# A change to a kernel

A Trainium2 kernel in raw Bass for eight cores. Each change is traced through the code before it is run; then its result is given, and at the end why.

## The inputs

From the reference program:

~~~python
kernel_name = 'mk_hybrid_d1_jaxref_r8_d144c7'
~~~

The reference program's inputs, by name, type and shape, before any split over the cores:

~~~text
L0_attn_a_x: float32 [4, 1024, 128]
L0_attn_a_ln1_w: float32 [128]
L0_attn_a_ln1_b: float32 [128]
L0_attn_a_ln2_w: float32 [128]
L0_attn_a_ln2_b: float32 [128]
L0_attn_a_time_decay: float32 [128]
L0_attn_a_time_first: float32 [128]
L0_attn_a_tmk: float32 [128]
L0_attn_a_tmv: float32 [128]
L0_attn_a_tmr: float32 [128]
L0_attn_a_att_kw: float32 [128, 128]
L0_attn_a_att_vw: float32 [128, 128]
L0_attn_a_att_rw: float32 [128, 128]
L0_attn_a_att_ow: float32 [128, 128]
L0_attn_a_f_tmk: float32 [128]
L0_attn_a_f_tmr: float32 [128]
L0_attn_a_f_kw: float32 [512, 128]
L0_attn_a_f_rw: float32 [128, 128]
L0_attn_a_f_vw: float32 [128, 512]
L0_attn_b_Wq: float32 [128, 128]
L0_attn_b_bq: float32 [128]
L0_attn_b_Wk: float32 [128, 128]
L0_attn_b_bk: float32 [128]
L0_attn_b_Wv: float32 [128, 128]
L0_attn_b_bv: float32 [128]
L0_attn_b_Wo: float32 [128, 128]
L0_attn_b_bo: float32 [128]
L0_attn_b_gamma: float32 [128]
L0_attn_b_beta: float32 [128]
L0_attn_b_rel_bias: float32 [16, 32, 32]
L0_ffn_gate: float32 [128, 8]
L0_ffn_W1: float32 [8, 128, 256]
L0_ffn_b1: float32 [8, 256]
L0_ffn_W2: float32 [8, 256, 128]
L0_ffn_b2: float32 [8, 128]
~~~

## The kernel

This version passes the check below. Parts that the changes do not touch are left out, as marked.

~~~python
from contextlib import ExitStack
from dataclasses import dataclass
import itertools
import numpy as np
import concourse.bass as bass
from concourse import mybir
F32 = mybir.dt.float32
BF16 = mybir.dt.bfloat16
F32R = mybir.dt.float32r
ALU = mybir.AluOpType
ACT = mybir.ActivationFunctionType
AX = mybir.AxisListType
P = 128
CORES = 8
B, T, C = 4, 1024, 128
PER_BATCH = CORES // B
NOWN = T // PER_BATCH
SLOTS = NOWN // P
TC = 256
NT = T // TC
CH = 512
NB = T // P
FB = 4
E, HB = 8, 2
NH, D = 16, 8
HG = 4
S = 32
SW = 20
EPS = 1e-5
NEG = -1.0e30
TERMS = 6
QK_ROWS = TERMS * D
REL0 = QK_ROWS
MASK0 = REL0 + 3 * SW
MAX0 = MASK0 + 2
MAX_PARTS = 2
ROWS = MAX0 + MAX_PARTS
KEY_ROWS = 64
VW = D + 1
# ... lines 40 to 44 left out
HALVES = 2
HQ, HS = NOWN // HALVES, SLOTS // HALVES
GROUPS = [(half, g) for half in range(HALVES) for g in range(HG)]
def banks_for_maxima(half):
    first = [[(j, slot, 0, CH, 0, False)] for j in range(HG) for slot in range(HS)] if half else []
# ... lines 50 to 52 left out
def packs_of_scores(half):
    pairs = [[[[(j, kb + i, 0, HQ, i * HQ) for i in range(2)] for j in (j0, j0 + 1)] for j0 in range(0, HG, 2)]
             for kb in range(0, 4 * half + 2, 2)]
    last = [[[(j, 4 * half + 2 + i, P, P, (j % 2) * HQ + i * P) for j in (j0, j0 + 1) for i in range(2)]
# ... lines 57 to 62 left out
PACKED = {
    "first": [("centre", P), ("mean", P), ("vecs", 22)],
# ... lines 65 to 68 left out
    "rel": [("rel", NH * S), ("grid_own", NOWN)],
# ... lines 70 to 72 left out
(LN1W, LN1B, LN2W, LN2B, DECAY, FIRST, TMK, TMV, TMR, FTMK, FTMR, GAM, BET, BO, BQ, BK,
 BV, C_EPS, C_EPS2, C_ONE) = range(20)
def build(nc, x, w, out):
    with ExitStack() as ctx:
        def sb(name, shape, dt=F32):
            return ctx.enter_context(nc.sbuf_tensor(name, shape, dt))
# ... lines 79 to 83 left out
        with ExitStack() as room:
            def product(name, shape):
                return room.enter_context(nc.sbuf_tensor(name, shape, F32R))
            HG_HI, HG_LO = (product(name, [P, NHG, HB, CH]) for name in ("gated_hi", "gated_lo"))
# ... lines 88 to 95 left out
        under_own = sb("under_own_gated", [P, 2 * NHG * HB * TC])
        X = sb("X", [P, T])
        XP = sb("XP", [P, T])
        H = sb("H", [P, T + 1])
        cst, at_col = {}, {}
        for group, fields in PACKED.items():
            if group == "rel":
# ... lines 103 to 120 left out
        WIDE_BUFS = [(RS[1][:].rearrange("p a n -> p (a n)"), *(t[:].rearrange("p a n -> p (a n)").unsqueeze(1)
# ... lines 122 to 127 left out
        HGT, R = [work[:, i] for i in (0, 1)], [work[:, i] for i in (2, 3)]
        OWN_HGT, OWN_R = ([work[:, j, i, :].rearrange("p (k n) -> p k n", k=HB) for i in range(2)] for j in (2, 3))
        QL = sb("QL", [P, HG, HG, NOWN], BF16)
        QU = sb("QU", [P, HG, HG, HQ], BF16)
        KK = sb("KK", [P, HG, HG, T], BF16)
        VS = sb("VS", [P, HG, VG + 32])
        def words(ap):
            return ap.bitcast(F32) if ap.dtype != F32 else ap
        space = [[under_gated[:, :], GATED_WORDS, 0],
                 [work[:].rearrange("p a b c -> p (a b c)"), 4 * HB * CH, 0],
                 [words(KK[:].rearrange("p a b c -> p (a b c)")), HG * HG * T // 2, 0],
                 [words(QU[:].rearrange("p a b c -> p (a b c)")), HG * HG * NOWN // 4, 0],
                 [words(QL[:].rearrange("p a b c -> p (a b c)")), HG * HG * NOWN // 2, 0],
                 [VS[:].rearrange("p a b -> p (a b)"), HG * (VG + 32), 0]]
        def cut(where, n):
            ap, size, used = space[where]
            assert used + n <= size, (where, used, n, size)
            space[where][2] += n
            return ap[:, used:used + n]
        GATED, WORK, IN_KK, IN_QU, IN_QL, IN_VS = range(6)
        w1_raw = cut(IN_QL, E * HB * P).rearrange("p (e n) -> p e n", e=E)
        w2_raw = cut(IN_QL, E * HB * P).rearrange("p (e k n) -> p e k n", e=E, k=HB)
        REL_WORDS = 3 * NOWN // 2
        REL3 = [under_own[:, g * REL_WORDS:(g + 1) * REL_WORDS].bitcast(BF16).rearrange("p (a n) -> p a n", a=3)
                for g in range(HG)]
        c_rel = cut(IN_QU, NH * S + NOWN)
        rel, grid = c_rel[:, 0:NH * S], c_rel[:, NH * S:]
        RF = [cut(IN_QU, NOWN), cut(IN_QU, NOWN), rel, grid]
        H2 = cut(IN_VS, T + 1)
        LN2_BUFS = (under_h[:, T // 2:T // 2 + TC], under_h[:, T + T // 2:T + T // 2 + TC].unsqueeze(1),
                    under_h[:, T + T // 2 + TC:2 * T].unsqueeze(1), under_h[:, T // 2 + TC:T])
        block = ctx.enter_context(nc.Block())
        def vec(i):
            return at_col["vecs"][:, i:i + 1]
        def tile(t, c, first=0):
            return t[:, first + c * TC:first + (c + 1) * TC]
# ... lines 164 to 169 left out
        def load_packed(e, g):
            rows = S if g == "rel" else P
            dst = c_rel[0:S] if g == "rel" else cst[g][:, :]
            e.dma_start(dst, w[g][0:rows]).then_inc(s_c[g], 16)
        class Norm:
            def __init__(self, tag, n, src, dst, src_ready, banks, twice=False, affine=None, keep=None,
# ... lines 176 to 180 left out
                self.n, self.src, self.dst, self.src_ready, self.banks = n, src, dst, src_ready, banks
# ... lines 182 to 197 left out
            def pe_centre(self, e, c):
# ... lines 199 to 204 left out
                if self.own_first:
                    ps, blocks = (t.rearrange("p (a two n) -> p a two n", two=2, n=P) for t in (self.cent_ps(c), self.src(c)))
                    for side in range(2):
                        for k, part in enumerate(("centre_even", "centre_odd")):
                            m = e.matmul(ps[:, :, side, :], at_col[part], blocks[:, :, (side + k) % 2, :], start=(k == 0),
# ... lines 210 to 223 left out
            def act_scale(self, e, c):
# ... lines 225 to 229 left out
                if self.twice:
                    ins = e.activation(logs[:, 0, :], self.var_ps(c), ACT.Ln, scale=1.0 + EPS, bias=vec(C_EPS2))
                else:
                    ins = e.activation(logs[:, 0, :], self.var_ps(c), ACT.Ln, bias=vec(C_EPS))
                if self.keep:
                    ins = e.activation(logs[:, 1, :], self.var_ps(c), ACT.Ln, bias=vec(C_EPS))
# ... lines 236 to 238 left out
            def dve(self, e, c):
                e.wait_ge(self.scaled, self.base + c + 1)
                dst = self.dst(c)
                _, _, factors, plain = self.bufs[c % self.nb]
                if self.affine:
                    dst = plain
# ... lines 245 to 250 left out
            def act_affine(self, e, c):
                e.wait_ge(self.normed, self.base + c + 1)
                e.activation(self.dst(c), self.bufs[c % self.nb][3], ACT.Identity, scale=vec(self.affine[0]),
                             bias=vec(self.affine[1])).then_inc(self.affined, 1)
# ... lines 255 to 270 left out
        class TimeMix:
# ... lines 272 to 280 left out
            WM = cut(IN_KK, 6 * P).rearrange("p (m h n) -> p m h n", m=3, h=2)
# ... lines 282 to 297 left out
            def dve_prepare(self, e):
# ... lines 299 to 301 left out
                e.wait_ge(s_c["first"], 16)
# ... lines 303 to 307 left out
                for m in range(3):
                    e.tensor_scalar(self.WM[:, m, 0, :], kvr[:, m, :], vec(TMK + m), None, ALU.mult)
                    last = e.tensor_scalar(self.WM[:, m, 1, :], kvr[:, m, :], mix1[:, m:m + 1], None, ALU.mult)
                last.then_inc(self.weights, 1)
            def act_prepare(self, e):
                e.activation(small[:, 7:8], vec(DECAY), ACT.Exp).then_inc(self.decay, 1)
                e.wait_ge(self.decay, 1)
                e.activation(negw, small[:, 7:8], ACT.Copy, scale=-1.0).then_inc(self.decay, 1)
            def pe_kvr(self, e, c):
# ... lines 317 to 326 left out
                for m, ps in enumerate((self.k(c), self.v(c), self.r_ps)):
                    for half, src in enumerate((self.hi(H, c), self.lo(H, c))):
                        last = e.matmul(ps, self.WM[:, m, half, :], src, start=(half == 0), stop=(half == 1),
                                        skip_group_check=True)
                last.then_inc(self.kvr, 1)
# ... lines 332 to 340 left out
            def dve_exponents(self, e, c):
# ... lines 342 to 347 left out
                e.tensor_tensor_scan(self.hi(self.PPC, c), negw.to_broadcast([P, TC]), self.k(c),
                                     self.PPC[:, c * TC:c * TC + 1], ALU.add, ALU.max).then_inc(self.max, 1)
# ... lines 350 to 352 left out
                e.scalar_tensor_tensor(out=self.PM[c % 2], in0=self.k(c), scalar=u, in1=self.lo(self.PPC, c),
                                       op0=ALU.add, op1=ALU.max).then_inc(self.pm, 1)
# ... lines 355 to 358 left out
                e.scalar_tensor_tensor(out=ea[:, 3, :], in0=self.k(c), scalar=u, in1=self.PM[c % 2],
                                       op0=ALU.add, op1=ALU.subtract).then_inc(self.expo, 1)
            def pool_exponent(self, e, c):
                e.wait_ge(self.pm, c + 1)
                e.tensor_tensor(self.EA[c % 2][:, 2, :], self.lo(self.PPC, c), self.PM[c % 2],
                                ALU.subtract).then_inc(self.expo_pool, 1)
# ... lines 365 to 368 left out
            def dve_scans(self, e, c):
                ex = self.EA[c % 2]
                e.wait_ge(self.exped, c + 1)
                e.tensor_tensor(self.EV[c % 2], ex[:, 1, :], self.v(c), ALU.mult).then_inc(self.ev, 1)
                if c:
                    e.wait_ge(self.bb, c)
                e.tensor_tensor_scan(self.hi(self.BBC, c), ex[:, 0, :], ex[:, 1, :], self.BBC[:, c * TC:c * TC + 1],
                                     ALU.mult, ALU.add).then_inc(self.bb, 1)
# ... lines 377 to 379 left out
                e.tensor_tensor_scan(self.hi(self.AAC, c), ex[:, 0, :], self.EV[c % 2], self.AAC[:, c * TC:c * TC + 1],
                                     ALU.mult, ALU.add).then_inc(self.aa, 1)
                e.tensor_tensor(self.NV[c % 2], ex[:, 3, :], self.v(c), ALU.mult).then_inc(self.nv, 1)
            def pool_sums(self, e, c):
# ... lines 384 to 387 left out
                e.tensor_tensor(self.G3[c % 2], ex[:, 2, :], self.lo(self.BBC, c), ALU.mult).then_inc(self.den0, 1)
                e.wait_ge(self.den0, c + 1)
                e.tensor_tensor(self.G3[c % 2], self.G3[c % 2], ex[:, 3, :], ALU.add).then_inc(self.den, 1)
                e.wait_ge(self.aa, c + 1)
                e.tensor_tensor(self.G1[c % 2], ex[:, 2, :], self.lo(self.AAC, c), ALU.mult).then_inc(self.g, 1)
            def dve_den(self, e, c):
                e.wait_ge(self.sig, c + 1)
                e.wait_ge(self.den, c + 1)
                e.scalar_tensor_tensor(out=self.G3[c % 2], in0=self.SG[c % 2][:, 0, :], scalar=1.0, in1=self.G3[c % 2],
                                       op0=ALU.add, op1=ALU.mult).then_inc(self.num, 1)
                e.wait_ge(self.g, c + 1)
                e.wait_ge(self.nv, c + 1)
                e.tensor_tensor(self.NV[c % 2], self.NV[c % 2], self.G1[c % 2], ALU.add).then_inc(self.num, 1)
                e.wait_ge(self.num, 2 * c + 2)
                e.tensor_tensor(self.NV[c % 2], self.NV[c % 2], self.SG[c % 2][:, 1, :], ALU.mult).then_inc(self.numa, 1)
# ... lines 403 to 409 left out
            def dve_rw(self, e, c):
                e.wait_ge(self.inv, c + 1)
                e.wait_ge(self.numa, c + 1)
                e.tensor_tensor(self.G1[c % 2], self.NV[c % 2], self.RC[c % 2], ALU.mult).then_inc(self.rw, 1)
# ... lines 414 to 420 left out
            def dve_add(self, e, c):
                e.wait_ge(self.out, c + 1)
                e.tensor_tensor(tile(XP, c), self.o_ps, tile(XP, c), ALU.add).then_inc(self.added, 1)
        class ChannelMix:
# ... lines 425 to 437 left out
            def dve_prepare(self, e, _):
                e.wait_ge(s_c["cm"], 16)
                e.tensor_scalar(self.WR[:, 0, :], at_col["f_rw"], vec(FTMR), None, ALU.mult)
                e.tensor_scalar(self.WR[:, 1, :], at_col["f_rw"], mix1[:, 4:5], None, ALU.mult).then_inc(self.weights, 1)
            def dve_mix(self, e, c):
# ... lines 443 to 445 left out
                e.tensor_scalar(self.TK[c % 2], tile(H2, c), mix1[:, 3:4], None, ALU.mult).then_inc(self.tk, 1)
                e.wait_ge(self.tk, c + 1)
                e.scalar_tensor_tensor(out=self.XK[c % 2], in0=tile(H2, c, 1), scalar=vec(FTMK), in1=self.TK[c % 2],
                                       op0=ALU.mult, op1=ALU.add).then_inc(self.xk, 1)
            def pe_r(self, e, c):
                ln2.wait_done(e, c + 1)
                if c == 0:
                    e.wait_ge(self.weights, 1)
                    e.wait_ge(rel_read, HG)
# ... lines 455 to 475 left out
            def act_sigmoid(self, e, c):
# ... lines 477 to 485 left out
                e.activation(self.LG[c % 2], sg[:, 0, :], ACT.Ln, bias=vec(C_ONE)).then_inc(self.logged, 1)
                e.wait_ge(self.logged, c + 1)
                e.activation(self.LG[c % 2], self.LG[c % 2], ACT.Exp, scale=-1.0).then_inc(self.inv, 1)
            def dve_square(self, e, c):
                r = self.RL[c % 2][:, 0:2, :]
                e.wait_ge(self.relu, c + 1)
                e.tensor_tensor(r, r, r, ALU.mult).then_inc(self.sq_dve, 1)
            def pool_square(self, e, c):
                r = self.RL[c % 2][:, 2:4, :]
                e.wait_ge(self.relu, c + 1)
                e.tensor_tensor(r, r, r, ALU.mult).then_inc(self.sq_pool, 1)
            def pool_residual(self, e, c):
                e.wait_ge(tm.added, c + 1)
                e.tensor_tensor(tile(X, c), tile(X, c), tile(XP, c), ALU.add).then_inc(self.xs, 1)
# ... lines 500 to 511 left out
            def pool_sigmoid(self, e, c):
                t = self.SG[c % 2][:, 1, :]
                e.wait_ge(self.inv, c + 1)
                e.tensor_tensor(t, t, self.LG[c % 2], ALU.mult).then_inc(self.gate, 1)
            def dve_finish(self, e, c):
# ... lines 517 to 519 left out
                e.tensor_tensor(kv, self.o_ps, sigmoid, ALU.mult).then_inc(self.kv, 1)
                e.wait_ge(self.kv, c + 1)
                e.wait_ge(self.xs, c + 1)
                e.tensor_tensor(tile(X, c), kv, tile(X, c), ALU.add).then_inc(self.xa, 1)
# ... lines 524 to 533 left out
        class Experts:
# ... lines 535 to 568 left out
            def pe_logits(self, e, c):
# ... lines 570 to 573 left out
                if self is f1 and c == 2:
                    e.wait_ge(self.turned_s, self.q0 + 1)
# ... lines 576 to 583 left out
            def dve_gates(self, e, i):
# ... lines 585 to 589 left out
                AT, GATED = (gate_small[:, i:i + 2, 0:nb * E].rearrange("p k (b e) -> p k b e", e=E)
                             for i in (5, 7))
                top, first, diff, ratio, both = (gate_m[:, i, 0:nb] for i in (0, 1, 2, 3, 4))
# ... lines 593 to 617 left out
                elif part == 2:
                    e.wait_ge(self.expd, self.q0 + q + 1)
# ... lines 620 to 640 left out
            def pe_turn(self, e, q):
                e.wait_ge(self.parts, self.q0 + q + 1)
# ... lines 643 to 648 left out
            def dve_turned(self, e, q):
                e.wait_ge(self.turned, self.q0 + q + 1)
                e.tensor_copy(self.gates(q), self.turn_ps[q][:, 0:self.width]).then_inc(self.turned_s, 1)
            def pe_z(self, e, s):
# ... lines 653 to 662 left out
                ps = self.z_ps[s % 2]
# ... lines 664 to 669 left out
            def pe_spread(self, e, s):
                q, ex = divmod(s, E)
                e.wait_ge(self.turned_s, self.q0 + q + 1)
# ... lines 673 to 676 left out
            def act_relu(self, e, s):
# ... lines 678 to 681 left out
                for k in range(HB):
                    ins = e.activation(self.room.r[s % 2][:, k, :], self.z_ps[s % 2][:, k, :], ACT.Relu,
                                       bias=at_col["b1"][:, ex * HB + k:ex * HB + k + 1])
                ins.then_inc(self.relu, 1)
            def dve_gate(self, e, s):
# ... lines 687 to 691 left out
                e.tensor_tensor(self.room.gated[s % 2], self.room.r[s % 2],
                                self.g_ps.unsqueeze(1).to_broadcast([P, HB, self.width]), ALU.mult).then_inc(self.gated, 1)
# ... lines 694 to 703 left out
            def hid_lo_part(self, e, s, made):
                e.wait_ge(self.hid_hi, self.s0 + s + 1)
                e.tensor_tensor(self.room.lo[:, s % NHG], self.room.gated[s % 2], self.room.hi[:, s % NHG].bitcast(F32),
                                ALU.subtract).then_inc(made, 1)
# ... lines 708 to 713 left out
            def pe_y_hi(self, e, s):
# ... lines 715 to 720 left out
                if self is f1 and s < E and ex % HALF == 0:
# ... lines 722 to 733 left out
            def dve_add(self, e, q):
                xc = self.x[:, q * self.width:(q + 1) * self.width]
                e.wait_ge(self.y, self.s0 + (q + 1) * E)
                e.tensor_tensor(xc, self.y_ps(q), xc, ALU.add).then_inc(self.added, 1)
# ... lines 738 to 745 left out
        def dve_weights_lo(e, i):
            raw, hi, lo = weight_parts[i]
            e.wait_ge(w_hi, i + 1)
            e.tensor_tensor(lo, raw, hi.bitcast(F32), ALU.subtract).then_inc((w1_split, w2_split)[i // 2], 1)
        def dve_b2(e, _):
# ... lines 751 to 758 left out
            for k in range(2):
                step(e.scalar_tensor_tensor(out=b2t[:, :], in0=b2p[:, :], scalar=at_col["b2_at"][:, k:k + 1],
                                            in1=(full, b2t[:, :])[k], op0=ALU.mult, op1=ALU.add))
                step(e.tensor_copy(b2p[:, :], b2t[:, :]))
        rel_mm, rel_read = sem("rel_product"), sem("rel_copied")
        rel_chain, rel_done = sem("rel_chain"), sem("rel_parts")
        rel_bank = (6, 7, 5, 6)
        def pe_rel(e, g):
            if g == 0:
                e.wait_ge(s_c["rel"], 16)
            if g == 3:
                e.wait_ge(rel_read, 1)
            e.matmul(bank[rel_bank[g]], rel[0:S, g * P:(g + 1) * P], grid[0:S, :], start=True, stop=True).then_inc(rel_mm, 1)
        def act_rel(e, g):
            e.wait_ge(rel_mm, g + 1 if g < 2 else HG)
            e.activation(RF[g], bank[rel_bank[g]], ACT.Copy, scale=GRID_SCALE).then_inc(rel_read, 1)
        def pool_rel(e, n):
            g, i = divmod(n, 4)
            f, p3 = RF[g], REL3[g]
            if n == 0:
                e.wait_ge(f1.parts, 2)
            if i == 0:
                e.wait_ge(rel_read, g + 1)
                e.tensor_scalar(p3[:, 0, :], f, 1.0, 1.0, ALU.mult, ALU.mult).then_inc(rel_chain, 1)
                return
            e.wait_ge(rel_chain, 3 * g + i)
            if i == 1:
                e.tensor_tensor(f, f, p3[:, 0, :], ALU.subtract).then_inc(rel_chain, 1)
            elif i == 2:
                e.tensor_scalar(p3[:, 1, :], f, 1.0, 1.0, ALU.mult, ALU.mult).then_inc(rel_chain, 1)
            else:
                e.tensor_tensor(p3[:, 2, :], f, p3[:, 1, :], ALU.subtract).then_inc(rel_done, 1)
# ... lines 791 to 799 left out
        NM = [cut_work(HS * HG).rearrange("p (s j) -> p s j", s=HS) for _ in range(2)]
        NU = [cut_work(HS * HG).rearrange("p (s j) -> p s j", s=HS) for _ in range(2)]
        NMAX = MAX_PARTS * HG
        N3 = [cut_work(HS * NMAX // 2, BF16).rearrange("p (s r) -> p s r", s=HS) for _ in range(2)]
        MXT = [cut_work(HQ // 2, BF16) for _ in range(2)]
        RCP = [cut_work(HS * HG).rearrange("p (s j) -> p s j", s=HS) for _ in range(2)]
        in_h = [[under_h[:, T * i + q * CH:T * i + (q + 1) * CH] for i in range(2)] for q in range(HALVES)]
        K3 = [[a[:, 0:CH // 2].bitcast(BF16), a[:, CH // 2:].bitcast(BF16), b[:, 0:CH // 2].bitcast(BF16)] for a, b in in_h]
        ATT = [b[:, CH // 2:].rearrange("p (s c) -> p s c", s=HS) for _, b in in_h]
        Q3 = [cst[g][:, 0:3 * HQ // 2].bitcast(BF16).rearrange("p (a n) -> p a n", a=3) for g in ("tm", "cm")]
        XO, HO = XP[:, 0:NOWN], XP[:, NOWN:T]
        KF = XP[:, 0:CH]
        QF = [HO[:, (1 - h) * HQ:(2 - h) * HQ] for h in range(HALVES)]
        OS = [X[:, i * CH:i * CH + HQ] for i in range(2)]
        ATTT = H[:, 0:NOWN]
        a_names = ("own_x", "k_mm", "k_hi", "k_split", "q_mm", "q_f32", "q_split", "vs", "prep", "v_mm", "q0_ld", "q_ld", "q1_ld", "q2_ld",
                   "k_ld", "u_ld", "rel_ld", "u_rel_ld", "key_rows", "mask_rows", "ready", "free", "n3", "n3c", "mxt", "scores", "exps", "pv",
                   "os", "rc", "att_done", "bqs", "rel0_ld", "k_f32", "k_split_2", "q_split_2")
        A = {n: sem(f"at_{n}") for n in a_names}
# ... lines 819 to 825 left out
        entry = {3: [("centre", 1)], 5: [("variance", 1)], 8: [("norm", 1)], 9: [("values", 0)], 11: [("keys", 1)],
                 13: [("queries", 1)], 14: [("values", 1)], 17: [("bias", 0)]}
        events, made, late_maxima = [], [0], []
        def make_pieces(upto):
            while made[0] < min(upto, len(pieces)):
                n = made[0]
                events.extend((kind, 0, arg) for kind, arg in entry.get(n, ()))
# ... lines 833 to 872 left out
        RINGED = ("piece", "max", "keys", "queries", "bias", "turn_out", "turn_att", "proj")
# ... lines 874 to 879 left out
        last_ring = max(no for kind, _, _, no in numbered if kind in ("piece", "max"))
        bank_of = [RING[no % len(RING)] if no <= last_ring else LATE_BANK for no in range(n)]
        last_in_bank = {i: max(no for no in range(n) if bank_of[no] == i) for i in RING}
        body = 1 + max(i for i, ev in enumerate(numbered) if ev[0] == "scores")
        tails = {name: [ev for ev in numbered[body:] if ev[0] in kinds] for name, kinds in (
            ("pe", ("pv", "turn_out", "turn_att", "proj")), ("dve", ("turn_out", "turn_att", "proj")), ("act", ("copy_out",)))}
        by_act = ('max', 'keys', 'queries')
        ringed = [ev for ev in numbered if ev[0] in RINGED]
# ... lines 888 to 894 stand in the diff
        unit_no = {unit: n for n, unit in enumerate(UNITS)}
        PVB = bank[1]
        s_ps = (pair[1], pair[3])
# ... lines 898 to 905 stand in the diff
            e.wait_ge(w2_split, 2)
            keys = KK[REL0:REL0 + KEY_ROWS, :, :, :].rearrange("p a b n -> p (a b) n")
            e.dma_start(keys, w["key_rows"].unsqueeze(1).to_broadcast([KEY_ROWS, NH, T])).then_inc(A["key_rows"], 16)
            mask_rows(e, QL, 0, NOWN, A["mask_rows"])
            for g in range(HG - 1):
                sp_lower_bias(e, g)
        def sp_lower_bias(e, g):
# ... lines 913 to 921 stand in the diff
            e.activation(bqs, vec(BQ), ACT.Copy, scale=SCALE).then_inc(A["bqs"], 1)
        def pool_attention_early(e):
            ln3.wait_normed(e, NT)
            e.memset(VS[:, :, VG:VG + 32], 0.0)
            e.memset(VS[:, :, 0:VG].rearrange("p g (k w) -> p g k w", w=VW)[:, :, :, D:VW], 1.0).then_inc(A["prep"], 1)
        own = at_col["own"]
        other_x = cut_work(NOWN).rearrange("p (s n) -> p s n", n=P)
        def pool_own_x(e):
            e.wait_ge(f1.added, 2)
            d, two = (t.rearrange(r, n=P, **k) for t, r, k in (
                (XO, "p (s n) -> p s n", {}), (X[:, :], "p (s two n) -> p s two n", {"two": 2})))
            e.tensor_scalar(d, two[:, :, 0, :], own[:, 0:1], 1.0, ALU.mult, ALU.mult).then_inc(A["own_x"], 1)
            e.tensor_scalar(other_x, two[:, :, 1, :], own[:, 1:2], 1.0, ALU.mult, ALU.mult).then_inc(A["own_x"], 1)
            e.wait_ge(A["own_x"], 2)
            e.tensor_tensor(d, d, other_x, ALU.add).then_inc(A["own_x"], 1)
        wq = at_col["wqkv"].rearrange("p (m n) -> p m n", m=3)
        def pe_keys(e, h, ps=k_first, made=A["k_mm"]):
            if h == 0:
                e.wait_ge(s_c["at"], 16)
            ln4.wait_done(e, h + 1)
            e.matmul(ps, wq[:, 1, :], H[:, h * CH:(h + 1) * CH], start=True, stop=True).then_inc(made, 1)
        def act_keys(e, h, ps=k_first, made=(A["k_mm"], 1)):
            e.wait_ge(*made)
# ... lines 945 to 963 stand in the diff
            e.wait_ge(split, 2)
            e.tensor_tensor(k3[2], KF, k3[1], ALU.subtract).then_inc(split, 1)
        def pe_queries(e, h, ps=q_first, made=A["q_mm"]):
            ln4.wait_done(e, h + 1)
            own_h = H[:, h * CH:(h + 1) * CH].rearrange("p (s two n) -> p s two n", two=2, n=P)[:, :, 0, :]
            e.matmul(ps[:, 0:HQ], wq[:, 0, :], own_h, start=True, stop=True).then_inc(made, 1)
        def act_queries(e, h, ps=q_first, made=(A["q_mm"], 1)):
            if h == 0:
                e.wait_ge(A["bqs"], 1)
# ... lines 973 to 994 stand in the diff
            for i in range(NB // HALVES):
                b = h * NB // HALVES + i
                m = e.matmul(PVB[:, i * P:(i + 1) * P], H[:, b * P:(b + 1) * P], wq[:, 2, :],
                             start=True, stop=True, skip_group_check=True)
            m.then_inc(A["v_mm"], 1)
        def act_values(e, h):
            e.wait_ge(A["prep"], 1)
            e.wait_ge(A["v_mm"], h + 1)
            for i in range(NB // HALVES):
                b = h * NB // HALVES + i
                dst = VS[:, :, b * HG * VW:(b + 1) * HG * VW].rearrange("p g (j w) -> p g j w", w=VW)[:, :, :, 0:D]
                src = PVB[:, i * P:(i + 1) * P].rearrange("p (g j d) -> p g j d", g=HG, j=HG)
                ins = e.activation(dst, src, ACT.Copy)
            ins.then_inc(A["vs"], 1)
        bias_out = small[:, 7:8]
        def sp_keys(e, h):
            if h == 0:
                e.wait_ge(A["key_rows"], 16)
            for p in range(3):
                if p == 0:
                    e.wait_ge(A["k_hi"], h + 1)
                else:
                    e.wait_ge(A[("k_split", "k_split_2")[h]], p + 1)
                for r in [r for r in range(TERMS) if K_PARTS[r] == p]:
                    dst = KK[r:QK_ROWS:TERMS].rearrange("p a b n -> p (a b) n")[:, :, h * CH:(h + 1) * CH]
                    e.dma_start(dst, K3[h][p]).then_inc(A["k_ld"], 16)
        def lower_queries(h):
            return QL[:, :, :, h * HQ:(h + 1) * HQ]
        def query_rows(e, h, p, dst, loaded):
            if p == 0:
                e.wait_ge(A["q_f32"], h + 1)
            else:
                e.wait_ge(A[("q_split", "q_split_2")[h]], p + 1)
            for r in [r for r in range(TERMS) if Q_PARTS[r] == p]:
                e.dma_start(dst[r:QK_ROWS:TERMS].rearrange("p a b n -> p (a b) n"), Q3[h][:, p, :]).then_inc(loaded, 16)
# ... lines 1030 to 1038 stand in the diff
            query_rows(e, 0, 1, lower_queries(0), A["q2_ld"])
        def sp_upper_queries(e):
            for p in range(3):
                query_rows(e, 1, p, QU, A["u_ld"])
        def sp_maxima(e, u):
            half, g = GROUPS[u]
            e.wait_ge(A["mxt"], u + 1)
            for dst in (lower_queries(half)[MAX0:ROWS, g], QU[MAX0:ROWS, g])[:1 + half]:
                e.dma_start(dst, MXT[u % 2][0:NMAX, :]).then_inc(nm_ld[u], 16)
        def query_columns(half, g, j, upper, q0, n):
            return (QU[:, g, j] if upper else lower_queries(half)[:, g, j])[:, q0:q0 + n]
        def pe_first_piece(e, i):
            e.wait_ge(A["key_rows"], 16)
            e.wait_ge(A["mask_rows"], 16)
            e.wait_ge(A["rel0_ld"], 16 * 3)
            e.wait_ge(A["k_ld"], 16 * 6)
# ... lines 1055 to 1061 stand in the diff
            f1.wait_hid_lo(e, f1.steps - 1)
            dve_attention(e, numbered[:1])
        def pe_attention_items(e, items):
            for kind, u, arg, no in items:
                half, g = GROUPS[u]
                if kind in RINGED:
                    bk = bank[bank_of[no]]
                    before = [k for k in range(no) if bank_of[k] == bank_of[no]]
                    if before:
                        e.wait_ge(*slot_free(before[-1]))
                if kind == "piece":
                    if no == 1:
                        e.wait_ge(f1.gated, f1.steps)
                    if no == 2:
                        e.wait_ge(f1.added, 2)
                    if (half, g, arg) == (0, 1, 0):
                        e.wait_ge(A["rel_ld"], 16 * 3 * (HG - 1))
                    if (half, g, arg) == (1, 0, 0):
                        e.wait_ge(A["q1_ld"], 16 * 6)
# ... lines 1081 to 1087 stand in the diff
                    m.then_inc(A["ready"], 1)
                elif kind == "max":
                    e.wait_ge(A["n3"], u + 1)
                    for i in range(HS):
                        m = e.transpose(bk.bitcast(BF16)[0:NMAX, i * P:(i + 1) * P], N3[u % 2][:, i, :], at_col["ident16"])
                    m.then_inc(A["ready"], 1)
                elif kind == "centre":
                    ln4.pe_centre(e, arg)
                elif kind == "variance":
                    ln4.pe_var(e, arg)
                elif kind == "keys":
                    pe_keys(e, arg, bk, A["ready"])
                elif kind == "queries":
# ... lines 1101 to 1103 left out
                elif kind == "bias":
                    e.matmul(bk[:, 0:1], at_col["wo"], vec(BV), start=True, stop=True).then_inc(A["ready"], 1)
                elif kind == "scores":
# ... lines 1107 to 1112 left out
                    ps = s_ps[no_unit % 2][:, b, :]
                    for j, kb, q0, n, c0 in PACKS[half][k][i][b]:
                        masked = kb >= 4 * half and kb % 2 == 0
                        m = e.matmul(ps[:, c0:c0 + n], KK[0:ROWS, g, j, kb * P:(kb + 1) * P],
                                     query_columns(half, g, j, kb >= 4, q0, n)[0:ROWS], start=True, stop=not masked,
                                     skip_group_check=True)
                        if masked:
                            m = e.matmul(ps[:, c0:c0 + P], at_col["ident16"],
                                         at_col["mask_t"], start=False, stop=True, skip_group_check=True)
                    m.then_inc(A["scores"], 1)
                elif kind == "pv":
# ... lines 1124 to 1130 left out
                    for i, b, j, kb, q0, n, c0 in sorted(parts, key=lambda p: (p[3], p[2])):
                        v0 = (kb * HG + j) * VW
                        m = e.matmul(PVB[32 * j:32 * j + 32, q0:q0 + n], VS[:, g, v0:v0 + 32],
# ... lines 1134 to 1150 left out
                elif kind == "proj":
                    e.wait_ge(*slot_free(item_of["turn_att", u, half]))
                    e.matmul(bk[:, 0:HQ], at_col["wo"], ATTT[:, half * HQ:(half + 1) * HQ], start=True, stop=True)\
                        .then_inc(A["ready"], 1)
        def dve_attention(e, items):
            for kind, u, arg, no in items:
                half, g = GROUPS[u]
                if kind in RINGED and kind not in by_act:
                    bk = bank[bank_of[no]]
                    e.wait_ge(A["ready"], no + 1)
                if kind == "piece":
                    for i, (j, slot, k0, n, c0, masked) in enumerate(ITEMS[half][arg]):
                        dst = (NU if k0 >= CH else NM)[u % 2][:, slot, j:j + 1]
                        if masked:
                            if no >= 2:
                                e.wait_ge(A["free"], freed[no - 2])
                            ins = e.tensor_tensor_reduce(dump[no % 2][i][:, 0:n], bk[:, c0:c0 + n], at_col["mask"][:, CH - n:],
                                                         1.0, 1e8 * NEG, ALU.add, ALU.max, dst)
                        else:
                            ins = e.tensor_reduce(dst, bk[:, c0:c0 + n], AX.X, ALU.max)
                    ins.then_inc(A["free"], 1)
                elif kind == "part":
                    dve_max_part(e, u, arg)
                elif kind == "norm":
                    ln4.dve(e, arg)
                elif kind == "bias":
                    e.tensor_tensor(bias_out, bk[:, 0:1], vec(BO), ALU.add).then_inc(A["free"], 1)
# ... lines 1178 to 1187 left out
                elif kind == "turn_out":
                    v = bk[:, 0:HQ].rearrange("p (s j w) -> p s j w", s=HS, j=HG)
                    e.reciprocal(RCP[u % 2].unsqueeze(3), v[:, :, :, D:VW]).then_inc(A["rc"], 1)
                    e.wait_ge(A["rc"], u + 1)
                    o = ATT[half][:, :, g * 32:(g + 1) * 32].rearrange("p s (j d) -> p s j d", j=HG)
                    e.tensor_tensor(o, v[:, :, :, 0:D], RCP[u % 2].unsqueeze(3).to_broadcast([P, HS, HG, D]),
                                    ALU.mult).then_inc(A["free"], 1)
                elif kind == "turn_att":
                    e.tensor_copy(ATTT[:, half * HQ:(half + 1) * HQ], bk[:, 0:HQ]).then_inc(A["free"], 1)
                elif kind == "proj":
                    e.wait_ge(A["own_x"], 3)
                    e.scalar_tensor_tensor(out=tile(XO, half), in0=bk[:, 0:HQ], scalar=bias_out, in1=tile(XO, half),
                                           op0=ALU.add, op1=ALU.add).then_inc(A["att_done"], 1)
                    e.wait_ge(A["att_done"], 1 + sum(v < u for v in done_with.values()))
                    e.sem_inc(A["free"], 1)
        def dve_max_part(e, u, i):
# ... lines 1204 to 1207 left out
            if i == 0:
                e.wait_ge(*slot_free(last_item[u]))
                if u >= 2:
                    e.wait_ge(A["mxt"], u - 1)
# ... lines 1212 to 1215 left out
            elif i == 1:
                e.tensor_scalar(part[0], nm, -1.0, None, ALU.mult).then_inc(n3c, 1)
            elif i == 2:
                e.scalar_tensor_tensor(out=part[1], in0=nm, scalar=-1.0, in1=part[0], op0=ALU.mult,
                                       op1=ALU.subtract).then_inc(A["n3"], 1)
        last_item = [item_of["piece", u, len(ITEMS[half]) - 1] for u, (half, _) in enumerate(GROUPS)]
        def act_attention(e, items):
            for kind, u, arg, no in items:
                if kind == "max":
                    if u >= 2:
                        e.wait_ge(nm_ld[u - 2], 16 * (1 + GROUPS[u - 2][0]))
                    e.wait_ge(A["ready"], no + 1)
                    e.activation(MXT[u % 2][0:NMAX, :], bank[bank_of[no]].bitcast(BF16)[0:NMAX, 0:HQ], ACT.Copy)\
                        .then_inc(A["mxt"], 1)
                elif kind == "keys":
                    act_keys(e, arg, bank[bank_of[no]], (A["ready"], no + 1))
                elif kind == "queries":
                    act_queries(e, arg, bank[bank_of[no]], (A["ready"], no + 1))
# ... lines 1234 to 1249 left out
                elif kind == "copy_out":
# ... lines 1251 to 1256 left out
                    e.activation(OS[u % 2], PVB[:, 0:HQ], ACT.Copy).then_inc(A["os"], 1)
# ... lines 1258 to 1265 left out
        f1 = Experts("f1", XP[:, :], T, CH, ln3, X[:, :], (1, 0), (4, 5), (5, 5), Room(HGT, R, HG_HI, HG_LO),
                     lambda e, s: e.wait_ge((tm.added, cm.relu)[s], NT),
                     lambda e, q: (ln2, ln3)[q].wait_normed(e, NT))
        def ln4_ready(e, c):
            e.wait_ge(s_c["at"], 16)
            e.wait_ge(f1.turned_s, 2)
            e.wait_ge(f1.added, c + 1)
        ln4 = Norm("ln4", HALVES, lambda c: chunk(X, c), lambda c: chunk(H, c), ln4_ready,
# ... lines 1274 to 1278 left out
        ln5 = Norm("ln5", NOWN // TC, lambda c: tile(XO, c), lambda c: tile(H, c, NOWN), ln5_ready, (4, 1), after=ln3)
# ... lines 1280 to 1284 left out
        f2 = Experts("f2", H[:, NOWN:2 * NOWN], NOWN, TC, ln5, XO, (0, 1), (4, 5), (4, 5),
                     Room(OWN_HGT, OWN_R, OWN_HI, OWN_LO), lambda e, s: e.wait_ge(A["exps"], len(UNITS) - 1 + s), f2_y_free,
                     after=f1, pool_steps=())
        stored = sem("stored")
        @block.sync
        def _(e):
            e.dma_start(tile(X, 0), tile(x, 0)).then_inc(s_x[0], 16)
            load_packed(e, "first")
# ... lines 1293 to 1296 left out
            e.dma_start(w1_raw, w["W1"]).then_inc(s_w1, 16)
            load_packed(e, "cm")
            load_packed(e, "rel")
            e.dma_start(w2_raw, w["W2"]).then_inc(s_w2, 16)
            for g in ("bits", "at"):
                load_packed(e, g)
# ... lines 1303 to 1310 stand in the diff
            sp_upper_queries(e)
            for u in range(2, len(GROUPS)):
                sp_maxima(e, u)
            for c in range(NOWN // TC):
                e.wait_ge(f2.added, f2.q0 + c + 1)
                e.dma_start(tile(out, c), tile(XO, c)).then_inc(stored, 16)
            e.wait_ge(stored, 16 * (NOWN // TC))
# ... lines 1318 to 1320 left out
        def second(stage, first=1):
            return lambda e, c: stage(e, first + c)
# ... lines 1323 to 1334 left out
        def _(e):
            e.preload_act_table_set("natural_log_exp_and_others")
            e.wait_ge(s_c["first"], 16)
            tm.act_prepare(e)
            act_attention_early(e)
            for stage, c in woven(
# ... lines 1341 to 1347 left out
                    (ln3.act_scale, 54.38, 63.84, 77.47, 91.58), (f1.act_hi, 56.02, 65.30, 78.93, 94.50),
                    (f1.act_gate_exp, 67.86, 97.24),
                    (f1.act_relu, 70.66, 75.83, 80.37, 83.32, 86.88, 89.48, 93.35, 94.83, 100.42, 102.52, 108.99, 111.67, 113.77, 118.30, 119.74, 124.97),
                    (f1.act_hid_hi, 81.52, 84.47, 85.93, 90.63, 92.40, 95.98, 101.57, 103.67, 108.04, 110.14, 112.82, 116.35, 124.02, 126.12, 127.90, 130.31),
                    (ln4.act_square, 111.09), (ln4.act_scale, 114.92), (ln4.act_affine, 117.30), (act_keys, 120.89),
                    (act_queries, 121.47), (act_query_rows, 121.48)):
                stage(e, c)
            ln4.act_square(e, 1)
            ln4.act_scale(e, 1)
            ln4.act_affine(e, 1)
# ... lines 1358 to 1365 left out
        def _(e):
            e.memset(H[:, 0:1], 0.0)
            e.memset(H2[:, 0:1], 0.0).then_inc(padded, 1)
            f1.pool_zero(e)
            for stage, c in woven(
# ... lines 1371 to 1377 stand in the diff
            pool_own_x(e)
            e.wait_ge(f1.turned, 2)
            f2.pool_zero(e)
            f2.pool_lo(e, 0)
            for stage, c in woven(
# ... lines 1383 to 1386 left out
        def _(e):
            e.wait_ge(s_c["first"], 16)
            for stage, c in woven(
# ... lines 1390 to 1395 left out
                    (f1.pe_logits, 55.84, 65.30, 78.93, 94.29),
                    (f1.pe_z, 69.08, 73.61, 75.17, 77.26, 81.67, 85.33, 88.79, 91.30, 96.26, 98.10, 101.72, 104.29, 111.78, 114.70, 118.16, 121.98),
                    (f1.pe_turn, 76.55, 104.03),
                    (f1.pe_spread, 78.64, 81.09, 84.20, 87.64, 90.17, 92.68, 94.65, 100.42, 105.67, 108.04, 110.41, 114.48, 117.01, 121.76, 124.74, 128.15),
                    (f1.pe_y_hi, 83.05, 86.71, 87.86, 93.36, 94.87, 99.48, 103.10, 105.89, 110.63, 116.08, 117.23, 120.83, 125.12, 127.22, 129.00, 131.41),
                    (f1.pe_y_lo, 84.87, 90.39, 92.90, 95.80, 97.64, 100.64, 106.82, 107.28, 113.16, 123.36, 123.82, 124.28, 126.63, 130.63, 132.34, 132.80),
                    (pe_first_piece, 131.40), (ln4.pe_centre, 108.69), (ln4.pe_var, 113.62), (pe_keys, 119.54), (pe_queries, 120.40)):
# ... lines 1403 to 1413 left out
        def _(e):
            tm.dve_prepare(e)
            for stage, c in woven(
# ... lines 1417 to 1419 left out
                    (tm.dve_rw, 27.88, 41.32, 45.04, 53.05), (tm.dve_add, 30.48, 42.84, 52.68, 54.85),
                    (ln2.dve, 35.75, 47.41, 56.17, 63.99), (cm.dve_mix, 38.30, 48.55, 57.31, 65.31),
                    (cm.dve_square, 43.18, 54.25, 63.17, 73.68), (cm.dve_finish, 49.54, 58.44, 71.49, 81.26),
                    (ln3.dve, 55.35, 64.81, 78.44, 92.89),
                    (f1.dve_gates, 66.13, 68.85, 70.89, 72.26, 95.51, 98.23, 100.27, 102.01),
# ... lines 1425 to 1431 stand in the diff
                    (dve_tail, 2.71, 3.97, 5.63), (second(ln5.dve), 9.35),
                    (second(f2.dve_gates, 4), 10.39, 13.69, 14.62, 15.35), (second(f2.dve_turned), 18.06),
                    (f2.dve_gate, 3.36, 4.63, 6.77, 8.74, 9.78, 13.08, 16.77, 18.33, 19.66, 20.99, 22.32, 23.81, 25.14, 26.47, 27.80, 29.13),
                    (dve_low_parts, 6.05, 7.38, 8.13, 11.86, 12.47, 17.38, 18.94, 20.27, 21.60, 23.09, 24.42, 25.75, 27.08, 28.41, 29.74, 30.49),
                    (f2.dve_add, 31.10, 31.63)):
# ... lines 1437 to 1448 left out
def shape_constants(s):
# ... lines 1450 to 1456 left out
    after = np.where(np.arange(P)[None, :] > np.arange(P)[:, None], NEG, 0.0).astype(np.float32)
# ... lines 1458 to 1460 left out
    keys = np.zeros((KEY_ROWS, T), np.float32)
    for p in range(3):
        keys[p * SW:(p + 1) * SW, :T // 2] = m[:T // 2, :SW].T
        keys[p * SW:(p + 1) * SW, T // 2:] = m[T // 2:, S - SW:].T
    keys[MAX0 - REL0:MAX0 - REL0 + MAX_PARTS] = 1.0
    if s:
        keys = keys.reshape(KEY_ROWS, SLOTS, 2, P)[:, :, ::-1].reshape(KEY_ROWS, T)
    queries = np.zeros((2, NOWN + HQ), np.float32)
    for i in range(2):
        if s == 0:
            keys[MASK0 - REL0 + i].reshape(SLOTS, 2, P)[i::2, 1] = NEG
        for q0 in (0, NOWN):
            queries[i, q0 + i * P:q0 + (i + 1) * P] = 1.0
    return {
# ... lines 1475 to 1481 left out
        "mask_t": bf16_bits(after.T), "key_rows": bf16_bits(keys), "query_rows": bf16_bits(queries),
    }
def layouts(inp):
    a = {k: np.asarray(v) for k, v in inp.items()}
    def by_width(m):
        return m.reshape(NH, D, -1).transpose(1, 0, 2).reshape(m.shape)
    def side(*parts):
        return np.concatenate(parts, axis=1)
    A, Bt, F = "L0_attn_a_", "L0_attn_b_", "L0_ffn_"
# ... lines 1491 to 1493 left out
    return {
# ... lines 1495 to 1505 left out
        "rel": a[Bt + "rel_bias"].reshape(HG, HG, S, S).transpose(2, 0, 3, 1).reshape(S, NH * S),
# ... lines 1507 to 1509 left out
def core_inputs(inputs):
# ... lines 1511 to 1513 left out
    for core in range(CORES):
# ... lines 1515 to 1518 left out
        for name in ("W1", "W2", "key_rows", "query_rows"):
# ... lines 1520 to 1539 left out
~~~

## The check

Each version is built for the chip and then run in the instruction-level simulator with its race detector on. The run must end, and the outputs must be finite and agree with the reference within bounds. A version can fail by a data race, a semaphore race, a deadlock, NaN or inf, wrong values, a read of memory that it has not written, or a refusal by the build. The simulator fills memory that was never written with NaN and refuses most reads of bytes that still belong to an earlier tile.

## Change 1, to the kernel above

~~~diff
--- before.py
+++ after.py
@@ -888,7 +888,7 @@
         freed = list(itertools.accumulate(kind not in by_act for kind, *_ in ringed))
         def slot_free(no):
             kind, u, _, _ = ringed[no]
-            return {"max": (A["mxt"], u + 1), "keys": (A["k_f32"], 1), "queries": (A["q_f32"], 2)}.get(kind, (A["free"], freed[no]))
+            return {"max": (A["mxt"], u + 1), "keys": (A["k_f32"], 2), "queries": (A["q_f32"], 2)}.get(kind, (A["free"], freed[no]))
         pack_no = {}
         for u, k, _ in UNITS:
             pack_no.setdefault((u, k), len(pack_no))
@@ -898,8 +898,8 @@
         k_first, q_first = bank[5], bank[1]
         rel_rows = [slice(REL0 + p * SW, REL0 + (p + 1) * SW) for p in range(3)]
         def mask_rows(e, dst, q0, n, loaded):
-            e.dma_start(dst[MASK0:MAX0].rearrange("p a b n -> p (a b) n"),
-                        w["query_rows"][:, q0:q0 + n].unsqueeze(1).to_broadcast([2, NH, n])).then_inc(loaded, 16)
+            rows = dst[MASK0:MAX0].rearrange("p a b n -> p (a b) n")
+            e.dma_start(rows, w["query_rows"][:, q0:q0 + n].unsqueeze(1).to_broadcast([2, rows.shape[1], n])).then_inc(loaded, 16)
         def sp_attention_early(e):
             ln3.wait_normed(e, NT)
             e.wait_ge(w1_split, 2)
@@ -913,9 +913,9 @@
             e.wait_ge(rel_done, g + 1)
             for p in range(3):
                 e.dma_start(QL[rel_rows[p], g, :, :], REL3[g][0:SW * HG, p, :]).then_inc(A["rel_ld" if g else "rel0_ld"], 16)
-        def sp_upper_bias(e):
-            mask_rows(e, QU, NOWN, HQ, A["u_rel_ld"])
-            for g in range(HG):
+        def sp_upper_bias(e, first, last):
+            mask_rows(e, QU[:, first:last], NOWN, HQ, A["u_rel_ld"])
+            for g in range(first, last):
                 for p in range(3):
                     e.dma_start(QU[rel_rows[p], g, :, :], REL3[g][(S - SW) * HG:, p, HQ:]).then_inc(A["u_rel_ld"], 16)
         def act_attention_early(e):
@@ -945,19 +945,10 @@
             e.activation(K3[h][0], ps, ACT.Identity, bias=vec(BK)).then_inc(A["k_hi"], 1)
             if h:
                 e.wait_ge(A["k_split"], 3)
-                e.activation(KF, ps, ACT.Identity, bias=vec(BK)).then_inc(A["k_f32"], 1)
-        def dve_keys(e, _):
-            k3, split = K3[0], A["k_split"]
-            e.wait_ge(A["k_hi"], 1)
-            e.scalar_tensor_tensor(out=KF, in0=k_first, scalar=vec(BK), in1=k3[0], op0=ALU.add,
-                                   op1=ALU.subtract).then_inc(split, 1)
-            e.wait_ge(split, 1)
-            e.tensor_copy(k3[1], KF).then_inc(split, 1)
-            e.wait_ge(split, 2)
-            e.tensor_tensor(k3[2], KF, k3[1], ALU.subtract).then_inc(split, 1)
-        def pool_keys(e):
-            k3, split = K3[1], A["k_split_2"]
-            e.wait_ge(A["k_f32"], 1)
+            e.activation(KF, ps, ACT.Identity, bias=vec(BK)).then_inc(A["k_f32"], 1)
+        def pool_keys(e, h):
+            k3, split = K3[h], A[("k_split", "k_split_2")[h]]
+            e.wait_ge(A["k_f32"], h + 1)
             e.tensor_tensor(KF, KF, k3[0], ALU.subtract).then_inc(split, 1)
             e.wait_ge(split, 1)
             e.tensor_scalar(k3[1], KF, 1.0, 1.0, ALU.mult, ALU.mult).then_inc(split, 1)
@@ -973,22 +964,14 @@
             e.wait_ge(*made)
             e.activation(Q3[h][:, 0, :], ps[:, 0:HQ], ACT.Identity, bias=bqs, scale=SCALE)
             e.activation(QF[h], ps[:, 0:HQ], ACT.Identity, bias=bqs, scale=SCALE).then_inc(A["q_f32"], 1)
-        def dve_queries(e, _):
-            q3, split = Q3[0], A["q_split"]
-            e.wait_ge(A["q_f32"], 1)
-            e.tensor_tensor(QF[0], QF[0], q3[:, 0, :], ALU.subtract).then_inc(split, 1)
+        def pool_split_queries(e, h):
+            q3, split = Q3[h], A[("q_split", "q_split_2")[h]]
+            e.wait_ge(A["q_f32"], h + 1)
+            e.tensor_tensor(QF[h], QF[h], q3[:, 0, :], ALU.subtract).then_inc(split, 1)
             e.wait_ge(split, 1)
-            e.tensor_copy(q3[:, 1, :], QF[0]).then_inc(split, 1)
+            e.tensor_scalar(q3[:, 1, :], QF[h], 1.0, 1.0, ALU.mult, ALU.mult).then_inc(split, 1)
             e.wait_ge(split, 2)
-            e.tensor_tensor(q3[:, 2, :], QF[0], q3[:, 1, :], ALU.subtract).then_inc(split, 1)
-        def pool_split_queries(e):
-            q3, split = Q3[1], A["q_split_2"]
-            e.wait_ge(A["q_f32"], 2)
-            e.tensor_tensor(QF[1], QF[1], q3[:, 0, :], ALU.subtract).then_inc(split, 1)
-            e.wait_ge(split, 1)
-            e.tensor_scalar(q3[:, 1, :], QF[1], 1.0, 1.0, ALU.mult, ALU.mult).then_inc(split, 1)
-            e.wait_ge(split, 2)
-            e.tensor_tensor(q3[:, 2, :], QF[1], q3[:, 1, :], ALU.subtract).then_inc(split, 1)
+            e.tensor_tensor(q3[:, 2, :], QF[h], q3[:, 1, :], ALU.subtract).then_inc(split, 1)
         def pe_values(e, h):
             if h:
                 e.wait_ge(A["vs"], 1)
@@ -1030,9 +1013,13 @@
         def act_query_rows(e, _):
             query_rows(e, 0, 0, lower_queries(0), A["q0_ld"])
         def pool_queries(e):
+            pool_keys(e, 0)
+            pool_split_queries(e, 0)
             query_rows(e, 0, 2, lower_queries(0), A["q_ld"])
-            pool_keys(e)
-            pool_split_queries(e)
+            for n in range(4 * (HG - 1), 4 * HG):
+                pool_rel(e, n)
+            pool_keys(e, 1)
+            pool_split_queries(e, 1)
             for p in range(3):
                 query_rows(e, 1, p, lower_queries(1), A["q1_ld"])
         def sp_queries(e):
@@ -1055,7 +1042,7 @@
             e.wait_ge(A["q0_ld"], 16 * 3)
             e.wait_ge(A["q_ld"], 16)
             e.wait_ge(A["q2_ld"], 16 * 2)
-            e.wait_ge(A["k_split"], 1)
+            e.wait_ge(A["k_f32"], 1)
             e.wait_ge(A["q_f32"], 1)
             pe_attention_items(e, numbered[:1])
         def dve_first_piece(e, i):
@@ -1081,7 +1068,7 @@
                     if (half, g, arg) == (1, 0, HG * HS):
                         e.wait_ge(A["k_ld"], 16 * 12)
                         e.wait_ge(A["u_ld"], 16 * 6)
-                        e.wait_ge(A["u_rel_ld"], 16 * 3 * HG + 16)
+                        e.wait_ge(A["u_rel_ld"], 16 * 3 * HG + 32)
                     for j, slot, k0, n, c0, _ in ITEMS[half][arg]:
                         m = e.matmul(bk[:, c0:c0 + n], query_columns(half, g, j, k0 >= CH, slot * P, P)[0:MAX0],
                                      KK[0:MAX0, g, j, k0:k0 + n], start=True, stop=True, skip_group_check=True)
@@ -1303,8 +1290,9 @@
             sp_attention_early(e)
             sp_keys(e, 0)
             sp_queries(e)
+            sp_upper_bias(e, 2, HG)
             sp_lower_bias(e, HG - 1)
-            sp_upper_bias(e)
+            sp_upper_bias(e, 0, 2)
             sp_maxima(e, 0)
             sp_keys(e, 1)
             sp_maxima(e, 1)
@@ -1371,7 +1359,7 @@
                     (tm.pool_exponent, 18.68, 24.88, 29.47, 40.31), (tm.pool_sums, 22.69, 31.95, 34.93, 46.59),
                     (cm.pool_residual, 30.97, 44.44, 53.19, 55.75), (cm.pool_sigmoid, 42.02, 52.29, 61.69, 75.70),
                     (cm.pool_square, 42.94, 54.25, 63.17, 73.50), (f1.pool_lo, 56.50, 65.78, 79.41, 94.98),
-                    (pool_rel, 103.58, 104.36, 105.74, 106.52, 107.72, 108.50, 109.88, 110.66, 111.86, 112.64, 114.02, 114.80, 116.00, 116.78, 118.16, 118.94)):
+                    (pool_rel, 103.58, 104.36, 105.74, 106.52, 107.72, 108.50, 109.88, 110.66, 111.86, 112.64, 114.02, 114.80)):
                 stage(e, c)
             pool_attention_early(e)
             pool_queries(e)
@@ -1425,7 +1413,7 @@
                     (f1.dve_turned, 77.02, 104.57),
                     (f1.dve_gate, 79.08, 82.03, 84.64, 88.19, 90.61, 93.23, 99.13, 100.87, 106.75, 108.54, 111.02, 115.06, 117.45, 123.32, 126.61, 129.02),
                     (f1.dve_hid_lo, 83.17, 85.78, 87.05, 91.75, 94.37, 97.09, 103.43, 104.91, 109.68, 112.16, 113.92, 118.59, 125.34, 127.75, 130.16, 131.43),
-                    (dve_first_piece, 133.00), (f1.dve_add, 107.94, 133.46), (ln4.dve, 116.27), (dve_keys, 121.62), (dve_queries, 124.46)):
+                    (dve_first_piece, 133.00), (f1.dve_add, 107.94, 133.46), (ln4.dve, 116.27)):
                 stage(e, c)
             dve_attention(e, numbered[1:body])
             for stage, c in woven(
~~~

### Trace

1. The diff, hunk by hunk.
- `slot_free`: the `"keys"` entry waits `k_f32` for 2 instead of 1.
- `mask_rows`: the broadcast count comes from the destination (`rows.shape[1]`) instead of `NH`.
- `sp_upper_bias(e, first, last)`: a range of groups of QU, with source REL3 and semaphore `u_rel_ld`.
- `act_keys`: the write of KF now happens for both h. `dve_keys` is removed and `pool_keys` takes h (KF, K3[h], `k_split` or `k_split_2`).
- `dve_queries` is removed and `pool_split_queries` takes h (QF[h], Q3[h]).
- `pool_queries`: both splits, with `pool_rel` 12..15 between them.
- `pe_first_piece`: waits `k_f32` 1 instead of `k_split` 1.
- The piece (1,0,8) waits `u_rel_ld` for 192+32.
- SP order: `sp_upper_bias(e, 2, HG)`, `sp_lower_bias(e, HG - 1)`, `sp_upper_bias(e, 0, 2)`.
- The Pool woven list loses `pool_rel` 12..15, and the DVE list loses two stages.

2. `k_f32` count. ACT increments it once per h, reaching 1 after h=0 and 2 after h=1. Only the second keys product is a ringed event (`11: [("keys", 1)]`), so reuse of its bank must wait for 2, as the new tuple does. `pool_keys(h)` waits `h + 1`. All three values agree. `q_f32` still counts 1 and 2 from `act_queries`.

3. PSUM bank `k_first`. Was the DVE read of it protecting something? `dve_keys` read `k_first`; now only ACT reads it, twice, and the second read increments `k_f32`. ACT is a strict FIFO by the Trainium skill's PSUM page, and the first activation's `k_hi` precedes it. `pe_first_piece` waits `k_f32` 1, so both reads are finished. This closes.

4. KF = XP[:, 0:512]. Can the new ACT write at h=0 hit readers of XP? `act_keys(0)` needs `k_mm` 1, which needs ln4's chunk 0, which needs `f1.added` >= 1 (`ln4_ready`). By then f1 has finished chunk 0 of XP. At h=1 ACT waits `k_split` 3, and Pool's third step of h=0 raises it to 3 after reading KF. The Pool chain is KF -= k3[0] (1), k3[1] (2), k3[2] (3), with waits 1 and 2 on it. K3[0][0] was written by ACT before KF. Later `pool_own_x` writes XO over KF, on Pool itself after `pool_keys(1)`, and behind Pool's own waits on `q_split_2` in `query_rows(e, 1, p, ...)`, whose increments come from Pool instructions issued after `pool_keys(1)`. No fault here.

5. Queries on Pool. The operands are SBUF (XP, cst), none PSUM, so they are legal for GpSimd. q_split goes 1, 2, 3 with waits 1 and 2. `query_rows(e, 0, 2, ...)` waits 3 on Pool and SP's p=1 rows wait 2. Removing the DVE blocks leaves no wait without an increment: `k_split` and `q_split` are both still raised to 3.

6. Masks for QU. `QU[:, 2:4][MASK0:MAX0]` rearranges to [2, 8, 256]. The source broadcasts to [2, 8, 256], so the shapes match. The increments on `u_rel_ld` are 2 mask DMAs and 12 bias DMAs, 14 x 16 = 224, and the wait asks 16*3*4 + 32 = 224. This is right.

7. Destination of the early upper bias. QU's bytes also hold RF. The cuts in IN_QU are `c_rel` at words 0..1023 (rel 0..511, grid 512..1023), RF[0] at 1024..1535 and RF[1] at 1536..2047. Each QU group is 4*256*2 bytes = 512 words. Group 0 is therefore RF[2], group 1 RF[3], group 2 RF[0] and group 3 RF[1]. Groups 2 and 3 are written first, so they need only rel groups 0 and 1 finished. SP has already waited `rel_done` >= 3 in `sp_lower_bias(e, 2)`. Groups 0 and 1 are written after `sp_lower_bias(e, 3)`, whose first line waits 4. The destinations close.

8. Source of the early upper bias. For g in range(2, 4) the DMA reads `REL3[g][(S - SW) * HG:, p, HQ:]`. At g=2, `rel_done` >= 3 covers it. At g=3, who has written REL3[3]? The writers are `pool_rel` n = 12 (p=0), 14 (p=1) and 15 (p=2), and n=15 raises `rel_done` to 4. `sp_upper_bias` holds no wait of its own, and the only wait for 4, `e.wait_ge(rel_done, g + 1)` in `sp_lower_bias(e, HG - 1)`, now stands after this call. Before, it stood before.

9. Could another wait on SP imply n=15? SP's waits before the call are `rel_done` 3, `k_hi` 1, `k_split` 2 and 3 (`sp_keys(e, 0)`) and `q_split` 2 (`sp_queries`, whose body is the single `query_rows(e, 0, 1, ...)`). Pool raises `q_split` to 2 in the second step of `pool_split_queries(e, 0)`. After that come its third step, the Pool DMA for p=2, and only then n = 12, 13, 14, 15. So every SP wait is met before n=12 even starts. Nothing forces SP behind Pool.

10. Timing by hand. After `q_split` = 2, SP issues two query DMAs, one mask DMA, three for g=2 and then three for g=3. In the same span Pool must do a 256-column subtract, wait `q_split` 3, issue a DMA and run four 512-column operations in a chain. The g=3 reads very probably start before or during the Pool writes. On any schedule the pair (DMA read of `under_own` words 2304..3071, Pool write of the same words) is unordered. SP's later wait of 4 comes after the DMAs are issued and does not order them.

11. Earlier contents of those bytes. Whether `under_own` holds something written before depends on left-out lines. If never written, the same access, if it ran first, would also be a read of unwritten bytes.

12. Deadlock check. Pool's `pool_keys(0)` waits on ACT, which depends on PE, ln4 and `f1.added`; none of the printed waits in that chain asks for `rel_done` 4. `sp_lower_bias(e, 3)` waits for Pool's n=15, which needs no SP act beyond those already issued. The first piece needs `rel0_ld`, from g=0 only. There is no printed cycle.

13. Weighing. Counts, banks, destination aliasing and KF reuse hold. The fault is the read of REL3[3] by `sp_upper_bias(e, 2, HG)`, unordered with `pool_rel` 12..15 on every schedule. The forecast is a data race in SBUF reported by the detector. A report as unwritten memory is the second possibility, and wrong values would follow if neither were caught.

Verdict before the run: it fails with a data race (chance of passing: 3 in 100).

### Result

The version failed with a data race.

~~~text
RaceCondition: Single-core race (core 0)
READ(under_own_gated) without proper synchronization with prior op WRITE(under_own_gated) which is Pool instruction #62, but this READ is only synchronized with Pool instructions through #59. The current op is SDMA packets on HWDGE queue of SP (qSPDynamicHW) engines 0,1,2,3,4,5,6,7,8,9 (#36 on engine 0).
Prior Instruction I-953 :  PL TensorScalarPtr wait:S[rel_copied]>=4 out=[dt.bfloat16@under_own_gated_set+4608:[[6144, 128], [1, 512]]] in=[dt.float32@QU_set+512:[[2048, 128], [1, 512]], 1, 1] op0=AluOpType.mult reverse0=False op1=AluOpType.mult reverse1=False apply_transpose=False is_tensor_scalar_addr=False is_scalar_tensor_tensor=False is_tensor_tensor_scan=False negate_second_output=False  update:S[rel_chain]++1
Current Instruction I-99 :  SP DMACopy out=[dt.bfloat16@QU_set+199680:[[4096, 20], [256, 4], [1, 256]]] in=[dt.bfloat16@under_own_gated_set+299776:[[6144, 80], [1, 1], [1, 256]]] queue=qSPDynamicHW mode=Copy oob_is_err=True cce_op=AluOpType.bypass single_packet=False ant_dge_precooked=False  update:S[at_u_rel_ld]+=16
~~~

## Why change 1 failed

Another version passed the same check. Against the failing version:

~~~diff
--- before.py
+++ after.py
@@ -152,7 +152,7 @@
                 for g in range(HG)]
         c_rel = cut(IN_QU, NH * S + NOWN)
         rel, grid = c_rel[:, 0:NH * S], c_rel[:, NH * S:]
-        RF = [cut(IN_QU, NOWN), cut(IN_QU, NOWN), rel, grid]
+        RF = [cut(IN_QU, NOWN), grid, rel, cut(IN_QU, NOWN)]
         H2 = cut(IN_VS, T + 1)
         LN2_BUFS = (under_h[:, T // 2:T // 2 + TC], under_h[:, T + T // 2:T + T // 2 + TC].unsqueeze(1),
                     under_h[:, T + T // 2 + TC:2 * T].unsqueeze(1), under_h[:, T // 2 + TC:T])
@@ -770,7 +770,7 @@
                 e.wait_ge(rel_read, 1)
             e.matmul(bank[rel_bank[g]], rel[0:S, g * P:(g + 1) * P], grid[0:S, :], start=True, stop=True).then_inc(rel_mm, 1)
         def act_rel(e, g):
-            e.wait_ge(rel_mm, g + 1 if g < 2 else HG)
+            e.wait_ge(rel_mm, g + 1 if g < 1 else HG)
             e.activation(RF[g], bank[rel_bank[g]], ACT.Copy, scale=GRID_SCALE).then_inc(rel_read, 1)
         def pool_rel(e, n):
             g, i = divmod(n, 4)
@@ -1290,9 +1290,9 @@
             sp_attention_early(e)
             sp_keys(e, 0)
             sp_queries(e)
-            sp_upper_bias(e, 2, HG)
+            sp_upper_bias(e, 0, HG - 1)
             sp_lower_bias(e, HG - 1)
-            sp_upper_bias(e, 0, 2)
+            sp_upper_bias(e, HG - 1, HG)
             sp_maxima(e, 0)
             sp_keys(e, 1)
             sp_maxima(e, 1)
~~~

The message names the pair. The DMA's source offset is 299776 = 48 × 6144 + 4864, which is row 48, element 4608 + 256: `REL3[3][(S - SW) * HG:, 0, HQ:]`. Its destination offset 3072 in row 48 is QU group 3. I-953 writes `REL3[3][:, 0, :]` at 4608, so it is `pool_rel` n=12.

`sp_upper_bias(e, 2, HG)` holds no wait. The wait for `rel_done` 4 is in `sp_lower_bias(e, HG - 1)`, which now follows it. SP's latest Pool wait is `q_split` 2 (likely Pool #59), and `pool_queries` starts n=12 only after that. The kernel before the change called `sp_lower_bias(e, HG - 1)` first.

The rule comes from the code and the DMA page: any semaphore wait is done by the issuing sequencer before dispatch, so a wait placed after the DMA does not hold it.

The repair is a cure. `sp_upper_bias(e, 0, HG - 1)` reads only groups covered by `rel_done` 3, and group 3 is read after the wait for 4. The new `RF` keeps the destinations safe: groups 0 to 2 hold RF[2], RF[1] and RF[0], already consumed, and RF[3] lies in group 3. Because RF[1] is now `grid`, `act_rel` waits for all four products from g=1.

On a chip the DMA could copy bytes not yet written, so harm is possible (not run).

The trace in hindsight. Steps 8 and 9 decided it: the only wait for 4 stands after the call, and no wait SP meets before the call needs n=12. The message agrees, with Pool known through #59 and the write at #62. Step 9's list of SP waits is incomplete: it leaves out `ln3.wait_normed`, `w1_split`, `w2_split` and the `key_rows` wait in `sp_keys(e, 0)`. Its sentence that every SP wait is met before n=12 starts therefore goes too far, since Pool waits for no `key_rows` DMA in the printed lines. None of those waits depends on n=12, so its conclusion that nothing forces SP behind Pool stands. The recount holds: REL3[3] begins at word 2304 (bf16 element 4608), and 14 DMAs give 224. Step 10's guess that the reads start early is not shown by the message, which reports missing order only. Step 11 rested on left-out lines, and the result does not settle what those bytes held before.

To carry over. When a call that issues DMAs is moved ahead of another call on the same queue, check whether the moved one relied on a wait inside the other, for each group index of its source as well as its destination.
